# A change to a kernel

A Trainium2 kernel in Tile. Each change is traced through the code before it is run; then its result is given, and at the end why.

## The inputs

From the reference program:

~~~python
kernel_name = 'mk_gnn_ffn_d2_gnn_r8_338f13'
~~~

The reference program's inputs, by name, type and shape:

~~~text
x: float32 [6250, 256]
src: int32 [106250]
dst: int32 [106250]
edge_attr_256: float32 [106250, 256]
edge_weight: float32 [106250]
L0_gnn_u: float32 [1, 256]
L0_gnn_W1: float32 [512, 256]
L0_gnn_b1: float32 [256]
L0_gnn_W2: float32 [512, 256]
L0_gnn_b2: float32 [256]
L0_ffn_W_gat: float32 [256, 16]
L0_ffn_att_src: float32 [4, 4]
L0_ffn_att_dst: float32 [4, 4]
L0_ffn_b_gat: float32 [16]
L0_ffn_ln_gamma: float32 [16]
L0_ffn_ln_beta: float32 [16]
L0_ffn_W1: float32 [4, 256, 512]
L0_ffn_b1: float32 [4, 512]
L0_ffn_W2: float32 [4, 512, 256]
L0_ffn_b2: float32 [4, 256]
L0_ffn_edge_index: int32 [2, 131072]
L1_gnn_Wp: float32 [128, 256]
L1_gnn_bp: float32 [128]
L1_gnn_W1: float32 [256, 128]
L1_gnn_b1: float32 [256]
L1_gnn_W2: float32 [256, 128]
L1_gnn_b2: float32 [256]
L1_ffn_sW1: float32 [256, 256]
L1_ffn_sb1: float32 [256]
L1_ffn_sW2: float32 [256, 128]
L1_ffn_sb2: float32 [128]
L1_ffn_sW3: float32 [128, 256]
L1_ffn_sb3: float32 [256]
L1_ffn_eW1: float32 [4, 256, 128]
L1_ffn_eb1: float32 [4, 128]
L1_ffn_eW2: float32 [4, 128, 64]
L1_ffn_eb2: float32 [4, 64]
L1_ffn_eW3: float32 [4, 64, 256]
L1_ffn_eb3: float32 [4, 256]
L1_ffn_gW: float32 [256, 4]
L1_ffn_gb: float32 [4]
~~~

## The kernel

This version passes the check below. Parts that the changes do not touch are left out, as marked.

~~~python
from contextlib import ExitStack
import concourse.bass as bass
import concourse.tile as tile
from concourse import mybir
from concourse.bass import IndirectOffsetOnAxis
from concourse._compat import with_exitstack
F32 = mybir.dt.float32
I32 = mybir.dt.int32
AF = mybir.ActivationFunctionType
OP = mybir.AluOpType
AX = mybir.AxisListType
PSUM = bass.MemoryType.PSUM
DRAM = bass.MemoryType.DRAM
P = 128
EPS = 1e-5
BIG = 2.0**127
def spread(n):
    cuts = [n] if n % 16 == 0 else [n // 16 * 16, n]
    return list(zip([0, *cuts[:-1]], cuts))
@with_exitstack
def general_path(ctx: ExitStack, tc: tile.TileContext, a: dict, out: bass.AP):
    nc = tc.nc
    N, D = a["x"].shape
    T = -(-N // P)
    NP = T * P
# ... lines 26 to 37 left out
    G = 8
# ... lines 39 to 45 left out
    PD = a["L1_gnn_Wp_T"].shape[1]
# ... lines 47 to 49 left out
    assert PD == P and S2 == P and a["L1_ffn_eW1"].shape[2] == P and X == 4 and NX == 4
    V, SC, TE, GP, SY = nc.vector, nc.scalar, nc.tensor, nc.gpsimd, nc.sync
    const = ctx.enter_context(tc.tile_pool(name="const", bufs=1))
    dram = ctx.enter_context(tc.tile_pool(name="dram", bufs=1, space=DRAM))
    jp = const.tile([P, P], I32, name="jp")
    GP.iota(jp, pattern=[[1, P]], base=0, channel_multiplier=-1)
    ident = const.tile([P, P], F32, name="ident")
    V.tensor_scalar(ident, jp, 0.0, None, op0=OP.is_equal)
    before = const.tile([P, P], F32, name="before")
    V.tensor_scalar(before, jp, 0.0, None, op0=OP.is_lt)
    trash_i = const.tile([P, 1], I32, name="trash_i")
    GP.iota(trash_i, pattern=[[1, 1]], base=NP, channel_multiplier=1)
# ... lines 62 to 87 left out
    y_dram = dram.tile([NP, D], F32, name="y_dram")
    hp_dram = dram.tile([NP, PD], F32, name="hp_dram")
    gat_dram = dram.tile([NP, HX + 2 * H], F32, name="gat_dram")
    WS = D + 1
    sum0 = [dram.tile([ROWS, WS], F32, name=f"sum0_{k}") for k in range(K1)]
    sum1 = [dram.tile([ROWS, PD], F32, name=f"sum1_{k}") for k in range(K1)]
# ... lines 94 to 96 left out
    for tables, w in ((sum0, WS), (sum1, PD)):
# ... lines 98 to 163 left out
    def gather(dst, table, idx):
        GP.indirect_dma_start(
            out=dst, out_offset=None, in_=table[0:NP, :],
            in_offset=IndirectOffsetOnAxis(ap=idx, axis=0),
        )
    def scatter(table, idx, src, add=True):
        more = {"compute_op": OP.add} if add else {}
        GP.indirect_dma_start(
# ... lines 172 to 180 left out
    edges = ctx.enter_context(tc.tile_pool(name="edges", bufs=1))
    src1 = edges.tile([P, T1], I32, name="src1")
# ... lines 183 to 185 left out
    with tc.tile_pool(name="ix", bufs=1) as ix:
# ... lines 187 to 190 left out
        V.tensor_copy(src1, wrapped_source(ix, raw_s, T1))
        dst1, bad1, away1 = destinations(edges, ix, raw_d, T1)
    groups1 = [(g, min(G, T1 - g)) for g in range(0, T1, G)]
# ... lines 194 to 198 left out
    ):
        wcat = wp.tile([P, 2, 2, D], F32, name="wcat")
        for i, n in enumerate(("L0_gnn_W1", "L0_gnn_W2")):
# ... lines 202 to 204 left out
        y_nodes = nodes(y_dram)
# ... lines 206 to 223 left out
    ):
        w1b = load_rows(wp, "w1b", a["L0_gnn_W1"][D : 2 * D, :])
        hbuf = [wp.tile([P, 2, WS], F32, name=f"h{i}") for i in range(4)]
        for h in hbuf:
            V.memset(h[:, :, D:WS], 1.0)
        ea_src = a["edge_attr_256"][0 : C1 * P, :].rearrange("(p t) d -> p t d", t=C1)
        def load_group(gi):
            g0, n = groups1[gi]
# ... lines 232 to 239 left out
            yg = wk.tile([P, G, D], F32, name="yg", bufs=3)
            for j in range(n):
                gather(yg[:, j, :], y_dram, src1[:, g0 + j : g0 + j + 1])
            return ea, yg
        ahead = load_group(0)
        for gi, (g0, n) in enumerate(groups1):
            ea, yg = ahead
            if gi + 1 < len(groups1):
# ... lines 248 to 250 left out
            V.tensor_tensor(
                eq[:, :n, :], pr[:, :n, :],
                dst1[:, g0 : g0 + n].unsqueeze(2).to_broadcast([P, n, P]), op=OP.is_equal,
            )
            scatter_rows(wk, eq, dst1, bad1, away1, g0, n, row1[:, g0 : g0 + n])
            for j in range(0, n, 2):
# ... lines 257 to 269 left out
                V.tensor_add(hs[:, :m, :], ph[:, :m, :], yg[:, j : j + m, :])
                h = hbuf[(g0 + j) // 2 % len(hbuf)]
# ... lines 272 to 281 left out
    with tc.tile_pool(name="gat", bufs=1) as gat:
        rows0 = gat.tile([P, T, RW], F32, name="rows0")
        gtab = gat.tile([P, T, HX + 2 * H], F32, name="gtab")
        with (
            tc.tile_pool(name="w2", bufs=1) as wp,
            tc.tile_pool(name="n2", bufs=2) as wk,
            tc.tile_pool(name="pt2", bufs=2, space=PSUM) as pst,
            tc.tile_pool(name="p2", bufs=2, space=PSUM) as psm,
        ):
# ... lines 291 to 296 left out
            for b in range(NB):
# ... lines 298 to 308 left out
                V.tensor_mul(
                    parts[0][:, :, 0:D], parts[0][:, :, 0:D],
                    cnt.unsqueeze(2).to_broadcast([P, TB, D]),
# ... lines 312 to 361 left out
    ):
        src2 = ip.tile([P, C2], I32, name="src2")
        at2 = ip.tile([P, C2], I32, name="at2")
        with tc.tile_pool(name="ix3", bufs=1) as ix:
            raw_s = ix.tile([P, C2], I32, name="raw_s")
            raw_d = ix.tile([P, C2], I32, name="raw_d")
            for i, r in enumerate((raw_s, raw_d)):
# ... lines 369 to 374 left out
        def load_group3(g0):
            sg = wk.tile([P, G, GW], F32, name="sg", bufs=3)
            dg = wk.tile([P, G, RW], F32, name="dg", bufs=3)
            for j in range(G):
                gather(sg[:, j, :], gat_dram, src2[:, g0 + j : g0 + j + 1])
            for j in range(G):
                gather(dg[:, j, :], soft[(g0 + j) % K2], at2[:, g0 + j : g0 + j + 1])
            return sg, dg
        ahead = load_group3(0)
        for g0 in range(0, C2, G):
# ... lines 385 to 389 left out
            V.tensor_tensor(
                eq, pr, dst2[:, g0 : g0 + G].unsqueeze(2).to_broadcast([P, G, P]),
# ... lines 392 to 421 left out
            V.tensor_mul(
                pay.rearrange("p g (x h) -> p g x h", h=H),
                sg[:, :, 0 : HX + H].rearrange("p g (x h) -> p g x h", h=H),
                ex[:, :, 0, :].unsqueeze(2).to_broadcast([P, G, X + 1, H]),
            )
            acc = dg[:, :, 2 * H :]
            V.tensor_mul(
                acc.rearrange("p g (x h) -> p g x h", h=H),
                acc.rearrange("p g (x h) -> p g x h", h=H),
                ex[:, :, 1, :].unsqueeze(2).to_broadcast([P, G, X + 1, H]),
# ... lines 432 to 438 left out
    def route(pool, s, g):
# ... lines 440 to 445 left out
        for k in range(4):
            V.memset(rank[:, :, k], float(3 - k))
            for j in range(4):
                if j < k:
                    V.tensor_add(rank[:, :, k], rank[:, :, k], c[j, k])
                elif j > k:
# ... lines 452 to 464 left out
        for i in range(2):
            V.tensor_mul(sel[i], sel[i], top[i].unsqueeze(2).to_broadcast([P, T, 4]))
        V.tensor_add(g, sel[0], sel[1])
    with tc.tile_pool(name="n4", bufs=1) as wk:
# ... lines 469 to 472 left out
        for b in range(NB):
# ... lines 474 to 486 left out
            for k in range(K2):
                acc = A[:, k, :, 2 * H :].rearrange("p t (x h) -> p t x h", h=H)
                V.tensor_mul(
                    acc, acc, d[:, k, :, :].unsqueeze(2).to_broadcast([P, TB, X + 1, H])
# ... lines 491 to 497 left out
            V.tensor_mul(
                ag[:, sl, :].rearrange("p t (x h) -> p t x h", h=H),
                s[:, :, 0:HX].rearrange("p t (x h) -> p t x h", h=H),
                s[:, :, HX:].unsqueeze(2).to_broadcast([P, TB, X, H]),
# ... lines 502 to 508 left out
        V.tensor_sub(ag, ag, mu.unsqueeze(2).to_broadcast([P, T, HX]))
# ... lines 510 to 515 left out
        V.tensor_mul(ag, ag, mu.unsqueeze(2).to_broadcast([P, T, HX]))
# ... lines 517 to 552 left out
                    py = psy.tile([P, D], F32, name="py")
# ... lines 554 to 566 left out
    ):
# ... lines 568 to 575 left out
        for b in range(NB):
            xn = layer_norm(wk, b * TB, TB)
            hp = wk.tile([P, TB, PD], F32, name="hp")
            for i in range(TB):
# ... lines 580 to 582 left out
                pm = psm.tile([P, PD], F32, name="pm")
                mm(pm, lambda c: xt[:, c * P : (c + 1) * P], lambda c: wpt[:, c, :])
                h = wk.tile([P, PD], F32, name="h")
# ... lines 586 to 588 left out
                ht = wk.tile([P, PD], F32, name="ht")
# ... lines 590 to 600 left out
    ):
        def load_group7(gi):
            g0, n = groups1[gi]
            hg = wk.tile([P, G, PD], F32, name="hg", bufs=3)
            for j in range(n):
                gather(hg[:, j, :], hp_dram, src1[:, g0 + j : g0 + j + 1])
            return hg
        ahead = load_group7(0)
        for gi, (g0, n) in enumerate(groups1):
            hg = ahead
            if gi + 1 < len(groups1):
# ... lines 612 to 620 left out
            for j in range(0, n, 4):
                m = min(4, n - j)
                pe = psm.tile([P, 4, PD], F32, name="pe")
                for i in range(m):
                    TE.matmul(
                        pe[:, i, :], eq[:, j + i, :], hg[:, j + i, :], start=True, stop=True
                    )
                es = wk.tile([P, 4, PD], F32, name="es", bufs=4)
# ... lines 629 to 637 left out
    ):
# ... lines 639 to 644 left out
        for b in range(NB):
            sl = slice(b * TB, (b + 1) * TB)
            parts = []
            for k in range(K1):
                s = wk.tile([P, TB, PD], F32, name=f"s{k}")
# ... lines 650 to 654 left out
            for i in range(TB):
                t = b * TB + i
                gt = wk.tile([P, PD], F32, name="gt")
# ... lines 658 to 673 left out
        V.tensor_sub(lg, lg, m.unsqueeze(2).to_broadcast([P, T, NX]))
# ... lines 675 to 677 left out
        V.tensor_mul(lg, lg, m.unsqueeze(2).to_broadcast([P, T, NX]))
# ... lines 679 to 730 left out
                py = psy.tile([P, D], F32, name="py")
# ... lines 732 to 736 left out
                    py = psy.tile([P, D], F32, name="py")
# ... lines 738 to 748 left out
def kernel_body(ctx: ExitStack, tc: tile.TileContext, a: dict, out: bass.AP):
    nc = tc.nc
    N, D = a["x"].shape
    T = -(-N // P)
    NP = T * P
# ... lines 754 to 766 left out
    G = 8
    G1 = 6
    NG = CW // G1
    NT = G1 // 2
    NR = CW // NT
# ... lines 772 to 779 left out
    PD = a["L1_gnn_Wp_T"].shape[1]
# ... lines 781 to 783 left out
    assert PD == P and S2 == P and a["L1_ffn_eW1"].shape[2] == P and X == 4 and NX == 4
    assert E1 >= WE and NR == len(QUARTERS) == 2 * NG and LAST < P
    KA, KB, KT, KM, NK = 640, 544, 848, 596.0, 12
    NW, NS = 96, 256 * P * N // E1
    assert C2 % 8 == 0 and KA % P == 0 and P % G == 0 and N <= 8192 - P and T >= NK
    V, SC, TE, GP, SY = nc.vector, nc.scalar, nc.tensor, nc.gpsimd, nc.sync
# ... lines 790 to 800 left out
    with ExitStack() as fast:
        const = fast.enter_context(tc.tile_pool(name="const", bufs=1))
        dram = fast.enter_context(tc.tile_pool(name="dram", bufs=1, space=DRAM))
# ... lines 804 to 809 left out
        with tc.tile_pool(name="numbers", bufs=1) as numbers:
            jp = numbers.tile([P, P], I32, name="jp")
            GP.iota(jp, pattern=[[1, P]], base=0, channel_multiplier=-1)
            V.tensor_scalar(ident, jp, 0.0, None, op0=OP.is_equal)
            jn = numbers.tile([P, P], I32, name="jn")
            GP.iota(jn, pattern=[[1, P]], base=0, channel_multiplier=0)
# ... lines 816 to 818 left out
            GP.iota(pid_i, pattern=[[1, 1]], base=0, channel_multiplier=1)
# ... lines 820 to 830 left out
        edges = fast.enter_context(tc.tile_pool(name="edges", bufs=1))
        src1 = edges.tile([P, T, NR, NT], I32, name="src1")
# ... lines 833 to 903 left out
        y_dram = dram.tile([NP, D], F32, name="y_dram")
        hp_dram = dram.tile([NP, PD], F32, name="hp_dram")
        gat_dram = dram.tile([NP, HX + 2 * H], F32, name="gat_dram")
        WS = D + 1
# ... lines 908 to 947 left out
        def gather(dst, table, idx):
            GP.indirect_dma_start(
                out=dst, out_offset=None, in_=table[0:NP, :],
                in_offset=IndirectOffsetOnAxis(ap=idx, axis=0),
            )
        def load_windows(b):
# ... lines 954 to 962 left out
            V.tensor_copy(
                flat3(src1[:, sl, :, :]), wrapped_source(wix, flat3(raw_s), [P, TB, CW])
# ... lines 965 to 977 left out
            for k, (lo, hi) in enumerate(QUARTERS):
# ... lines 979 to 992 left out
        def chunk(q):
            return [(k, t) for k in (q, q + NG) for t in range(NT)]
        def of_chunk(v, q):
            return v[:, q:NR:NG]
        def equal(pool, w, q):
            eq = pool.tile([P, G1 * P], F32, name="eq")
            found, at = {}, 0
            for k in (q, q + NG):
# ... lines 1001 to 1004 left out
                V.tensor_tensor(
                    found[k], lane[:, None, lo * Q : hi * Q].to_broadcast([P, NT, n]),
                    dst1[:, w, k, :].unsqueeze(2).to_broadcast([P, NT, n]), op=OP.is_equal,
# ... lines 1008 to 1092 left out
        y_nodes = nodes(y_dram)
        gtab = gat.tile([P, T, GW], F32, name="gtab")
        a_dst = gat.tile([P, T, H], F32, name="a_dst")
        with ExitStack() as layer:
# ... lines 1097 to 1113 left out
            groups1 = [(w, g) for w in range(T) for g in range(NG)]
            def load_attr(q):
                w, g = groups1[q]
                ea = wea.tile([P, G1, D], F32, name="ea")
# ... lines 1118 to 1127 left out
            ):
                wcat = w0.tile([P, 2, 2, D], F32, name="wcat")
                for i, n in enumerate(("L0_gnn_W1", "L0_gnn_W2")):
# ... lines 1131 to 1143 left out
                    )
                    for i in range(t1 - t0):
                        t = t0 + i
                        xn = wk.tile([P, D], F32, name="xn")
                        SC.activation(
                            xn, x_all[:, t, :], AF.Identity, bias=off[:, i : i + 1],
                            scale=rs[:, i : i + 1],
                        )
                        xt = wk.tile([P, D], F32, name="xt")
                        transposed(pst, xt, xn)
                        pm = psm.tile([P, 2, D], F32, name="pm")
                        mm(pm, lambda c: xt[:, c * P : (c + 1) * P], lambda c: wcat[:, c, :, :])
                        yb = wk.tile([P, D], F32, name="yb")
                        V.tensor_add(yb, pm[:, 0, :], b1)
                        SC.activation(b_all[:, t, :], pm[:, 1, :], AF.Copy)
                        SY.dma_start(y_nodes[:, t, :], yb)
                    if t1 == TB:
                        for w in range(TB):
                            count_below(w)
                        find_starts(psq, 0)
                    if b == 1:
                        b2, w1b, w2b, wg, att_s, att_d = load_weights()
                        load_windows(0)
                    if 2 <= b <= 3:
                        make_keys(ix, b - 2)
                    if b >= 4:
                        ahead[b - 4] = load_attr(b - 4)
            with (
                tc.tile_pool(name="e1", bufs=2) as wk,
                tc.tile_pool(name="y0", bufs=1) as wy,
                tc.tile_pool(name="pt1", bufs=2, space=PSUM) as pst,
                tc.tile_pool(name="ph1", bufs=3, space=PSUM) as psh,
                tc.tile_pool(name="pe1", bufs=1, space=PSUM) as pse,
# ... lines 1177 to 1183 stand in the diff
                    for b in range(4)
# ... lines 1185 to 1199 stand in the diff
                        for n in (q + 1, q + 2):
                            if n < len(groups1) and n not in ahead:
                                ahead[n] = load_attr(n)
                        equals[q] = equal(wk, *groups1[q])
                    ea = ahead[q]
                    et[k] = wk.tile([P, 2, D], F32, name="et", bufs=4)
                    transposed(
                        pst, et[k].rearrange("p j d -> p (j d)"),
                        ea[:, j : j + 2, :].rearrange("p j d -> p (j d)"), 4,
                    )
                def hidden(k):
                    q, j = pairs[k]
                    ph = psh.tile([P, 2, D], F32, name="ph")
                    e = et.pop(k)
                    for i in range(2):
                        mm(
# ... lines 1216 to 1222 stand in the diff
                        SC.activation(h[:, :, D:WS], ones[:, 0:G1].unsqueeze(2), AF.Copy)
                    SC.activation(h[:, j : j + 2, 0:D], y, AF.Relu)
                def add_up(q):
                    w, g = groups1[q]
                    if g == 0:
                        sums[w] = pse.tile([P, WS], F32, name="pe")
                    h, eq = hbuf[q % 2], equals.pop(q)
                    for j in reversed(range(NT)):
                        for i, k in ((1, g + NG), (0, g)):
                            lo, hi = quarters(w, k)
                            if hi - lo == 4:
                                TE.matmul(
                                    sums[w], eq[k][:, j, :], h[:, i * NT + j, :],
                                    start=g == 0 and j == NT - 1 and i == 1,
                                    stop=g == NG - 1 and j == 0 and i == 0,
                                )
                                continue
                            for b in range(lo, hi):
                                at = slice((b - lo) * Q, (b - lo + 1) * Q)
                                TE.matmul(
                                    sums[w][b * Q : (b + 1) * Q, :], eq[k][:, j, at],
                                    h[:, i * NT + j, :], start=g == 0 and j == NT - 1,
                                    stop=g == last_of[b] and j == 0,
                                )
                def end_of(w):
                    pe = sums.pop(w)
                    rc = wk.tile([P, 1], F32, name="rc")
                    V.tensor_scalar(rc, pe[:, D:WS], 1.0, None, op0=OP.max)
                    V.reciprocal(rc, rc)
                    ag = wk.tile([P, D], F32, name="o")
                    V.tensor_scalar(ag, pe[:, 0:D], rc, None, op0=OP.mult)
                    V.tensor_add(b_all[:, w, :], b_all[:, w, :], b2)
                    yield
# ... lines 1256 to 1274 left out
                    pg = psm.tile([P, D], F32, name="pt")
                    mm(
                        pg[:, 0:HX], lambda c: b_all[:, w, c * P : (c + 1) * P],
                        lambda c: wg[:, c, :],
                    )
                    hb = wk.tile([P, HX], F32, name="hb")
                    SC.activation(hb, pg[:, 0:HX], AF.Copy)
                    pa = wk.tile([P, HX], F32, name="pa")
                    for v, dst in ((att_s, gtab[:, w, HX + H :]), (att_d, a_dst[:, w, :])):
                        V.tensor_mul(pa, hb, v)
                        V.tensor_reduce(
                            dst, pa.rearrange("p (h x) -> p h x", h=H), axis=AX.X, op=OP.add
                        )
                    V.tensor_copy(
                        gtab[:, w, 0:HX].rearrange("p (x h) -> p x h", h=H),
                        hb.rearrange("p (h x) -> p x h", h=H),
                    )
                    if w % TB == TB - 1:
                        yield
                        sl = slice(w - TB + 1, w + 1)
                        SC.dma_start(nodes(gat_dram)[:, sl, :], gtab[:, sl, :])
                def background():
                    for b in range(1, NB):
                        for w in range(b * TB, (b + 1) * TB):
                            count_below(w)
                            yield
                        find_starts(psm, b)
                        yield
                        load_windows(b)
                        yield
                        if b == 1:
                            count_good()
                            yield
                        for k in range((b - 1) * 18, min(b * 18, KT // 8)):
# ... lines 1309 to 1333 stand in the diff
                    if k % (NPC * NG) == 0 and k:
                        work.append(end_of(k // (NPC * NG) - 1))
                    if k == len(pairs) - 1:
                        work.append(end_of(T - 1))
                while work:
                    for n in list(work):
                        if next(n, work) is work:
                            work.remove(n)
        sums = attention.enter_context(tc.tile_pool(name="sums", bufs=1))
        acc = sums.tile([P, T, HV], F32, name="acc")
        count = sums.tile([P, T], F32, name="count")
        V.memset(count, 0.0)
        weights = fast.enter_context(tc.tile_pool(name="ew", bufs=1, side="right"))
        ew = weights.tile([P, T1], F32, name="ew")
        experts = fast.enter_context(ExitStack())
        w5 = experts.enter_context(tc.tile_pool(name="w5", bufs=2, side="right"))
        n5 = experts.enter_context(tc.tile_pool(name="n5", bufs=2, side="right"))
# ... lines 1351 to 1357 stand in the diff
            units, starts = [], {}
            for t0 in range(0, T - 1, 8):
                t1 = min(t0 + 8, T) if t0 + 9 < T else T
                for e in range(X):
                    starts[len(units)] = e
                    units += [(e, t, min(2, T - t)) for t in range(t0, t1, 2)]
            follows = dict(zip(starts, list(starts)[1:]))
            b1 = w5.tile([P, X, NF], F32, name="b1", bufs=1)
            with nc.allow_non_contiguous_dma(reason="a bias, one element a partition"):
                SY.dma_start(b1, a["L0_ffn_b1"].rearrange("e (f p) -> p e f", p=P))
            weights, hidden, sent = {}, {}, {}
            def load(u0):
                e = starts[u0]
                loaded = (
                    load_rows(w5, "w1", a["L0_ffn_W1"][e]),
                    load_rows(w5, "w2", a["L0_ffn_W2"][e]),
                    bcast_row(w5, "b2", a["L0_ffn_b2"][e]),
                )
                for u in range(u0, follows.get(u0, len(units))):
                    weights[u] = loaded
            def first(u, f0):
                e, t0, n = units[u]
                if f0 == 0:
                    hidden[u] = n5.tile([P, NF, 2, P], F32, name="hh")
                ph = psh.tile([P, 2, 2, P], F32, name="ph")
                for f in (f0, f0 + 1):
                    mm(
                        ph[:, f - f0, :n, :], lambda c: weights[u][0][:, c, f * P : (f + 1) * P],
                        lambda c: moving(t0, n, c),
                    )
                for f in (f0, f0 + 1):
                    SC.activation(
                        hidden[u][:, f, :n, :], ph[:, f - f0, :n, :], AF.Gelu,
                        bias=b1[:, e, f : f + 1],
                    )
                newest[0] = hidden[u][:, f0, 0, 0:1]
            def second(u, i):
                e, t0, n = units[u]
                if i == 0:
                    sent[u] = psy.tile([P, 2, D], F32, name="py")
                py = sent[u]
                mm(
                    py[:, i, :], lambda f: hidden[u][:, f, i, :],
                    lambda f: weights[u][1][:, f, :], NF,
                )
                if i == n - 1:
                    sent[u] = n5.tile([P, 2, D], F32, name="ys")
                    V.tensor_tensor(
                        sent[u][:, :n, :], py[:, :n, :],
                        weights[u][2][:, None, :].to_broadcast([P, n, D]), op=OP.add,
                    )
                    SY.dma_start(
                        nodes(y1_dram[t0 // 2])[:, 0:n, e * D : (e + 1) * D],
                        sent.pop(u)[:, :n, :],
                    )
                    hidden.pop(u)
                    for t in range(t0, t0 + n):
                        written[t] += 1
            load(0)
            for f in range(0, NF, 2):
                first(0, f)
                yield
            for u in range(len(units)):
                if u in follows:
                    load(follows[u])
                for i in range(2):
                    if i < units[u][2]:
                        second(u, i)
                        yield
                    if u + 1 < len(units):
                        first(u + 1, 2 * i)
                        yield
        def advance(queue, n):
# ... lines 1431 to 1436 stand in the diff
            tc.tile_pool(name="n2", bufs=1) as n2,
            tc.tile_pool(name="w6", bufs=1) as w6,
            tc.tile_pool(name="n6", bufs=2) as n6,
            tc.tile_pool(name="e3", bufs=2) as wk,
            tc.tile_pool(name="pa3", bufs=2, space=PSUM) as psa,
            tc.tile_pool(name="po3", bufs=1, space=PSUM) as pso,
            tc.tile_pool(name="px3", bufs=1, space=PSUM) as psx,
        ):
            rest = n2.tile([P, T, H], F32, name="rest")
            V.tensor_copy(part[:, 0, :, :], a_dst)
            V.tensor_sub(rest, a_dst, part[:, 0, :, :])
            V.tensor_copy(part[:, 1, :, :], rest)
            V.tensor_sub(rest, rest, part[:, 1, :, :])
            V.tensor_copy(part[:, 2, :, :], rest)
            px = psx.tile([P, P + 2 * G * HV], F32, name="px")
            lanes = px[:, 0:P]
            V.tensor_copy(lanes, lane)
            lane64 = n2.tile([P, T], BF16, name="lane64")
            V.tensor_scalar(lane64, lane[:, 0:T], 64.0, None, op0=OP.add)
            NA = KA // G
            HG = G // 2
            rows, near, got, pas, zs, pps, Bs, pos = {}, {}, {}, {}, {}, {}, {}, {}
            def groups(g):
                rb = wk.tile([P, G, P], BF16, name="rb")
# ... lines 1461 to 1473 stand in the diff
                if half == 0:
                    if g not in rows:
                        rows[g] = groups(g)
                    if g + 1 < NA:
                        rows[g + 1] = groups(g + 1)
                    V.tensor_scalar(rows[g], rows[g], pid, None, op0=OP.is_equal)
                    pas[g] = psa.tile([P, G, NK * H], F32, name="pa")
                for j in range(half * HG, (half + 1) * HG):
                    for i in range(3):
                        TE.matmul(
                            pas[g][:, j, 0 : n * H], rows[g][:, j, :],
                            part[:, i, b0 : b0 + n, :].rearrange("p t h -> p (t h)"),
                            start=i == 0, stop=i == 2,
                        )
                if half == 1:
                    rows.pop(g)
                    near[g] = wk.tile([P, G, NK], F32, name="A", bufs=3)
                    V.tensor_tensor(
                        near[g][:, :, 0:n], lanes[:, None, b0 : b0 + n].to_broadcast([P, G, n]),
                        high[:, g * G : (g + 1) * G].unsqueeze(2).to_broadcast([P, G, n]),
                        op=OP.is_equal,
                    )
            def weigh(g):
                n = near_blocks(g)[1]
                za = wk.tile([P, G, NK, H], F32, name="za", bufs=1)[:, :, 0:n, :]
                V.tensor_mul(
                    za, pas.pop(g)[:, :, 0 : n * H].rearrange("p g (b h) -> p g b h", h=H),
                    near[g][:, :, 0:n].unsqueeze(3).to_broadcast([P, G, n, H]),
                )
                z = wk.tile([P, G, H], F32, name="z")
                V.tensor_reduce(z, za.rearrange("p g b h -> p g h b"), axis=AX.X, op=OP.add)
                V.tensor_add(z, z, got[g][:, :, HV:])
                V.scalar_tensor_tensor(z, z, 0.2, z, op0=OP.mult, op1=OP.max)
                SC.activation(z, z, AF.Exp)
                zs[g] = z
            def spread_out(g, half):
# ... lines 1510 to 1512 left out
                if half == 0:
                    V.tensor_mul(
                        pay.rearrange("p g (x h) -> p g x h", h=H),
                        got.pop(g)[:, :, 0:HV].rearrange("p g (x h) -> p g x h", h=H),
                        zs.pop(g).unsqueeze(2).to_broadcast([P, G, X + 1, H]),
# ... lines 1518 to 1520 left out
                V.tensor_tensor(
                    pps[g, half][:, :, 0:n, :],
                    pay[:, js, :].unsqueeze(2).to_broadcast([P, HG, n, HV]),
                    near[g][:, js, 0:n].unsqueeze(3).to_broadcast([P, HG, n, HV]), op=OP.mult,
                )
                if half == 1:
                    near.pop(g)
                Bs[g, half] = wk.tile([P, HG, P], F32, name="B", bufs=3)
                k = g * G + half * HG
                V.tensor_tensor(
                    Bs[g, half], lanes[:, None, :].to_broadcast([P, HG, P]),
                    low[:, k : k + HG].unsqueeze(2).to_broadcast([P, HG, P]), op=OP.is_equal,
                )
            def add_up(g, half):
# ... lines 1535 to 1538 left out
                B, pp = Bs.pop((g, half)), pps.pop((g, half))
# ... lines 1540 to 1545 left out
                if half == 1:
                    V.tensor_add(acc[:, b0 : b0 + n, :], acc[:, b0 : b0 + n, :], po)
                    pos.pop(g)
            def count_last(k):
                b = wk.tile([P, G, P], BF16, name="b", bufs=1)
                V.tensor_tensor(
                    b, lanes[:, None, :].to_broadcast([P, G, P]),
                    low[:, k : k + G].unsqueeze(2).to_broadcast([P, G, P]), op=OP.is_equal,
                )
                q = wk.tile([P, G, T], BF16, name="q", bufs=1)
                V.tensor_tensor(
                    q, lane64[:, None, :].to_broadcast([P, G, T]),
                    high[:, k : k + G].unsqueeze(2).to_broadcast([P, G, T]), op=OP.is_equal,
                )
                pc = psy.tile([P, 2, D], F32, name="py")[:, 0, :]
# ... lines 1561 to 1563 left out
            z_last = n2.tile([P, T, H], F32, name="z_last")
# ... lines 1565 to 1573 left out
            def last_edges():
                one = n2.tile([P, 1], F32, name="one")
# ... lines 1576 to 1578 left out
                pl = psy.tile([P, 2, D], F32, name="py")[:, 0, 0:GW]
                TE.matmul(pl, pick, gtab[:, T - 1, :], start=True, stop=True)
                last = n2.tile([P, GW], F32, name="last")
# ... lines 1582 to 1585 left out
                big = n2.tile([P, 2], F32, name="big")
                for i, v in enumerate((a_dst, gtab[:, :, HV:])):
# ... lines 1588 to 1592 left out
                V.tensor_mul(z_last, z_last, count.unsqueeze(2).to_broadcast([P, T, H]))
# ... lines 1594 to 1600 left out
            bg = bcast_row(n2, "bg", a["L0_ffn_b_gat_T"])
            gamma = bcast_row(n2, "gamma", a["L0_ffn_ln_gamma_T"])
            beta = bcast_row(n2, "beta", a["L0_ffn_ln_beta_T"])
            def gates(t0, n):
                sl = slice(t0, t0 + n)
                def some(name, *shape):
                    return n2.tile([P, 8, *shape], F32, name=name)[:, 0:n]
# ... lines 1608 to 1613 left out
                V.tensor_mul(
                    ag.rearrange("p t (x h) -> p t x h", h=H),
                    acc[:, sl, 0:HX].rearrange("p t (x h) -> p t x h", h=H),
                    den.unsqueeze(2).to_broadcast([P, n, X, H]),
# ... lines 1618 to 1620 left out
                mu = n2.tile([P, 8], F32, name="mu")[:, 0:n]
                V.tensor_reduce(mu, ag, axis=AX.X, op=OP.add)
                V.tensor_scalar(mu, mu, 1.0 / HX, None, op0=OP.mult)
                V.tensor_sub(ag, ag, mu.unsqueeze(2).to_broadcast([P, n, HX]))
# ... lines 1625 to 1632 left out
                V.tensor_mul(ag, ag, mu.unsqueeze(2).to_broadcast([P, n, HX]))
# ... lines 1634 to 1642 left out
                V.tensor_tensor(
                    ge, s.unsqueeze(2).to_broadcast([P, n, X, X]),
                    s.unsqueeze(3).to_broadcast([P, n, X, X]), op=OP.is_ge,
# ... lines 1646 to 1658 left out
                V.tensor_tensor(
                    sel, rank.unsqueeze(2).to_broadcast([P, n, 2, X]),
# ... lines 1661 to 1663 left out
                V.tensor_mul(pick, sel, s.unsqueeze(2).to_broadcast([P, n, 2, X]))
# ... lines 1665 to 1673 left out
                V.tensor_mul(pick, sel, top.unsqueeze(3).to_broadcast([P, n, 2, X]))
# ... lines 1675 to 1697 left out
            def node_values(ws):
# ... lines 1699 to 1701 left out
                for i, w in enumerate(ws):
                    for e in range(X):
                        V.scalar_tensor_tensor(
                            x_all[:, w, :], ys.pop((w, e)), gate[:, w, e : e + 1], x_all[:, w, :],
# ... lines 1706 to 1721 left out
                for i, w in enumerate(ws):
# ... lines 1723 to 1731 left out
                    pt = psy.tile([P, 2, D], F32, name="py")[:, 0, :]
# ... lines 1733 to 1738 left out
                    ph = psy.tile([P, 2, D], F32, name="py")[:, 0, 0:P]
# ... lines 1740 to 1743 left out
                for w in ws:
                    py = psy.tile([P, 2, D], F32, name="py")
                    TE.transpose(py[:, 0, 0:P], hts[w], ident)
                    mm(py[:, 1, :], lambda c: hts[w], lambda c: w1t, 1)
                    hp = n6.tile([P, PD], F32, name="hp")
# ... lines 1749 to 1752 left out
            src_of, dst_of = (
                v.rearrange("p w a t -> p (w a t)")[:, 0:T1] for v in (src1, dst1)
            )
            NC = -(-T1 // P)
            from_i = n2.tile([P, NC], I32, name="from_i")
            from_n = n2.tile([P, NC], F32, name="from_n")
            def edge_columns():
                GP.iota(from_i, pattern=[[P, NC]], base=0, channel_multiplier=1)
# ... lines 1761 to 1790 left out
                        pt = psy.tile([P, 2, D], F32, name="py")[:, 0, 0:n]
# ... lines 1792 to 1812 left out
            def run(some, tables):
                for item in list(some):
                    if item[1] == tables:
                        item[1] = next(item[0], None)
                        if item[1] is None:
                            some.remove(item)
            def start_steps():
                if not routing and waiting:
                    t0, n = waiting.pop(0)
                    routing.append([gates(t0, n), False])
                w = done["begun"]
                can = min(done["gates"], done["loads"]) - w
                if not begun and (can >= 2 or can == 1 and w == T - 1):
                    ws = list(range(w, min(w + 2, T)))
                    done["begun"] += len(ws)
                    begun.append(ws)
                    steps.append([node_values(ws), False])
            def slot(n=1):
                if n and (k < NA or k == NA + 5 or slots[0] % 5 == 0):
                    advance(layers, n)
                slots[0] += 1
                run(steps, False)
                load_outputs()
                start_steps()
            def tables():
                for some in (steps, routing):
                    run(some, True)
            def complete(t1):
                while ends and ends[0] <= t1:
                    waiting.append((passed[0], ends[0] - passed[0]))
                    passed[0] = ends.pop(0)
            passed, slots = [0], [0]
            last_columns = list(range(KB, KT, G))
            counted = False
            for k in range(NA + 5):
                if k == 1:
                    own_edges()
# ... lines 1850 to 1863 stand in the diff
                if there in range(NA):
# ... lines 1865 to 1870 stand in the diff
                if k < NA:
                    fetch(k, 6)
                if now in range(NA):
                    score(now, 1)
                run(routing, False)
                slot(int(k < 62))
                if there in range(NA):
                    spread_out(there, 1)
                for _ in range(2):
                    if last_columns:
                        count_last(last_columns.pop(0))
                if not last_columns and not counted:
                    routing.append([last_edges(), False])
                    counted = True
                if counted and 0 <= before < NA:
                    complete(near_blocks(before + 1)[0] if before + 1 < NA else T)
            k = NA + 5
            while layers or steps or routing or waiting or done["begun"] < T:
                slot()
                tables()
                run(routing, False)
        experts.close()
        attention.close()
        BT = 4
        small = T - T % BT - 2 * BT
        blocks = [(t, BT) for t in range(0, small, BT)]
        blocks += [(t, 2) for t in range(small, T - 3, 2)] + [(t, 1) for t in range(T - 3, T)]
        with (
            tc.tile_pool(name="w8", bufs=1, side="right") as wp,
            tc.tile_pool(name="e7", bufs=2) as wk,
            tc.tile_pool(name="pe7", bufs=2, space=PSUM) as pse,
            tc.tile_pool(name="p7", bufs=1, space=PSUM) as psm,
            tc.tile_pool(name="ph9", bufs=2, space=PSUM) as psh,
            tc.tile_pool(name="py9", bufs=2, space=PSUM) as psy,
            tc.tile_pool(name="px9", bufs=1, space=PSUM) as psx,
        ):
# ... lines 1907 to 1936 left out
            for g2 in g2s:
                GP.memset(g2[last, :, :, :], 1.0)
# ... lines 1939 to 1948 left out
            GP.memset(nothing, 0.0)
# ... lines 1950 to 1973 left out
            def gates2(b):
# ... lines 1975 to 1979 left out
                V.tensor_sub(s, s, m.unsqueeze(2).to_broadcast([P, n, NX]))
# ... lines 1981 to 1985 left out
                V.tensor_mul(score, s, m.unsqueeze(2).to_broadcast([P, n, NX]))
                V.tensor_copy(s, score)
                ge = area(2 * NQ, q * NX).rearrange("p (n k j) -> p n k j", k=NX, j=NX)
                V.tensor_tensor(
                    ge, s.unsqueeze(2).to_broadcast([P, n, NX, NX]),
                    score.unsqueeze(3).to_broadcast([P, n, NX, NX]), op=OP.is_ge,
# ... lines 1992 to 2006 left out
                V.tensor_tensor(
                    sel, rank.unsqueeze(2).to_broadcast([P, n, 2, NX]),
# ... lines 2009 to 2011 left out
                V.tensor_mul(pick, sel, score.unsqueeze(2).to_broadcast([P, n, 2, NX]))
# ... lines 2013 to 2022 left out
                V.tensor_mul(pick, sel, share.unsqueeze(3).to_broadcast([P, n, 2, NX]))
# ... lines 2024 to 2028 left out
            def experts2(b):
# ... lines 2030 to 2059 left out
                    if e + 1 < NX:
                        first(e + 1)
                        yield
                    then(e)
                    yield
                while b not in routed:
                    yield
                for i in range(n):
                    t = t0 + i
                    for some in ((-1, 0), (1, 2), (3,)):
                        py = psy.tile([P, 2, D], F32, name="py")
                        for k, e in enumerate(some):
                            if e < 0:
                                mm(py[:, k, :], lambda c: h2[:, i, :], lambda c: sw3[:, c, :], 1)
                            else:
                                mm(
                                    py[:, k, :], lambda c: g2[:, e, i, :],
                                    lambda c: ew3[:, e, :], 1,
                                )
                        for k, e in enumerate(some):
                            if e < 0:
                                V.tensor_add(x_all[:, t, :], x_all[:, t, :], py[:, k, :])
                            else:
                                V.scalar_tensor_tensor(
                                    x_all[:, t, :], py[:, k, :], gate[:, t, e : e + 1],
                                    x_all[:, t, :], op0=OP.mult, op1=OP.add,
                                )
                        if some[0] > 0:
                            yield
                for ps, tt, rows in node_parts(out, t0, t0 + n):
                    SY.dma_start(rows, x_all[ps, tt, :])
            groups2 = [range(t, min(t + G1, T1)) for t in range(0, T1, G1)]
            src_of, dst_of = (
                v.rearrange("p w a t -> p (w a t)")[:, 0:T1] for v in (src1, dst1)
# ... lines 2094 to 2100 stand in the diff
                equals[k] = wk.tile([P, G1, NW], F32, name="eq", bufs=3)
                for j, t in enumerate(groups2[k]):
                    V.tensor_scalar(
                        equals[k][:, j, :], lanes[:, 0:NW], dst_of[:, t : t + 1],
                        ew[:, t : t + 1], op0=OP.is_equal, op1=OP.mult,
                    )
            def add_up(k):
                hg, eq = gathered.pop(k), equals.pop(k)
                for j, t in enumerate(groups2[k]):
                    n0 = first_node(t)
                    for b, (t0, n) in enumerate(blocks):
                        lo, hi = max(n0, t0 * P), min(n0 + NW, (t0 + n) * P)
                        if lo >= hi:
                            continue
                        if b not in sums:
                            sums[b] = pse.tile([P, BT * P], F32, name="pe")
                            TE.matmul(
                                sums[b][:, 0 : n * P], ident, nothing[:, 0 : n * P],
                                start=True, stop=False,
                            )
                        after = first_node(t + 1) if t + 1 < T1 else NP
                        TE.matmul(
                            sums[b][:, lo - t0 * P : hi - t0 * P], hg[:, j, :],
                            eq[:, j, lo - n0 : hi - n0], start=False,
                            stop=after >= (t0 + n) * P,
                        )
                        if after >= (t0 + n) * P:
                            complete.append(b)
            def roots(b):
                n = blocks[b][1]
                root = wk.tile([P, BT, P], F32, name="gt")[:, 0:n, :]
                pe = sums.pop(b)[:, 0 : n * P].rearrange("p (w k) -> p w k", k=P)
                SC.activation(root, pe, AF.Sqrt)
                return [(b, i, root) for i in range(n)]
            complete, ends, coming, routes, layers, routed = [], [], [], [], [], set()
            ended = [0] * len(blocks)
            def step_ends(k):
                for item in list(ends):
                    if next(item[1], ends) is ends:
                        ends.remove(item)
                        b = item[0]
                        ended[b] += 1
                        if ended[b] == blocks[b][1]:
                            routes.append(gates2(b))
                            layers.append(experts2(b))
                if coming and (k % 2 or coming[0][0] * BT >= small):
# ... lines 2147 to 2153 stand in the diff
            k = 0
            while k < len(groups2) or complete or coming or ends or routes or layers:
                if k + AHEAD < len(groups2):
                    fetch(k + AHEAD)
                if k + 1 < len(groups2):
                    weights_of(k + 1)
                if k < len(groups2):
                    add_up(k)
                advance(layers, 1)
                step_ends(k)
                if k >= LATE:
                    advance(layers, 1)
                    advance(routes, 1)
                while complete:
                    coming += roots(complete.pop(0))
                advance(routes, 1)
                advance(layers, 2)
                if k >= LATE:
                    step_ends(k)
                k += 1
        with (
            tc.tile_pool(name="chk", bufs=1) as wk,
            tc.tile_pool(name="pchk", bufs=1, space=PSUM) as psm,
        ):
            pg = psm.tile([P, NB + 7], F32, name="pg")
            TE.matmul(pg[:, 0 : NB + 1], ones, good[:, 0 : NB + 1], start=True, stop=True)
            TE.matmul(pg[:, NB + 1 :], ones, good2, start=True, stop=True)
            n = wk.tile([P, NB + 7], F32, name="n")
            V.tensor_copy(n, pg)
            miss = wk.tile([P, 4], F32, name="miss")
            V.tensor_reduce(miss[:, 0:1], n[:, 0:NB], axis=AX.X, op=OP.add)
            V.tensor_tensor(miss[:, 0:1], miss[:, 0:1], n[:, NB : NB + 1], op=OP.not_equal)
            for i in range(2):
                k = NB + 1 + 2 * i
# ... lines 2188 to 2206 left out
def kernel(**inputs):
# ... lines 2208 to 2215 left out
    for name, a in inputs.items():
# ... lines 2217 to 2221 left out
        elif name in _BY_EXPERT:
# ... lines 2223 to 2234 left out
~~~

## The check

Each version is built for the chip and then run in the instruction-level simulator with its race detector on. The run must end, and the outputs must be finite and agree with the reference within bounds. A version can fail by a data race, a semaphore race, a deadlock, NaN or inf, wrong values, a read of memory that it has not written, or a refusal by the build. The simulator fills memory that was never written with NaN and refuses most reads of bytes that still belong to an earlier tile. Tile gives a tile its slot at its first write; tiles of one tag take their slots in the order in which the code first writes them, while other ready work may be reordered; a deadlock over slots is found when the kernel is built.

## Change 1, to the kernel above

~~~diff
--- before.py
+++ after.py
@@ -1177,7 +1177,6 @@
                 tc.tile_pool(name="p1", bufs=2, space=PSUM) as psm,
             ):
                 hbuf = [wy.tile([P, G1, WS], F32, name=f"h{i}") for i in range(2)]
-                seen = wy.tile([P, 1], F32, name="seen")
                 sources, equals, et, sums = {}, {}, {}, {}
                 last_of = [
                     max(k % NG for k, (lo, hi) in enumerate(QUARTERS) if lo <= b < hi)
@@ -1185,15 +1184,16 @@
                 ]
                 pairs = [(q, j) for q in range(len(groups1)) for j in range(0, G1, 2)]
                 NPC = G1 // 2
-                def load_sources(q, j0, after):
-                    if after >= 0:
-                        p, j = pairs[after]
-                        GP.tensor_copy(seen, hbuf[p % 2][:, j, 0:1])
+                def load_sources(k):
+                    q, j = pairs[k]
                     w, g = groups1[q]
-                    if j0 == 0:
-                        sources[q] = wk.tile([P, G1, D], F32, name="yg", bufs=3)
-                    for j, (k, t) in list(enumerate(chunk(g)))[j0 : j0 + 2]:
-                        gather(sources[q][:, j, :], y_dram, src1[:, w, k, t : t + 1])
+                    sources[k] = wk.tile([P, 2, D], F32, name="yg", bufs=3 * NPC)
+                    if NPC <= k < 3 * NPC:
+                        p, i = pairs[k - NPC]
+                        h = hbuf[p % 2][:, i, 0:1]
+                        GP.tensor_copy(sources[k][:, :, 0:1], h.unsqueeze(1).to_broadcast([P, 2, 1]))
+                    for i, (n, t) in enumerate(list(chunk(g))[j : j + 2]):
+                        gather(sources[k][:, i, :], y_dram, src1[:, w, n, t : t + 1])
                 def turn(k):
                     q, j = pairs[k]
                     if j == 0:
@@ -1216,7 +1216,7 @@
                             ph[:, i, :], lambda c: e[:, i, c * P : (c + 1) * P],
                             lambda c: w1b[:, c, :],
                         )
-                    y = sources[q][:, j : j + 2, :]
+                    y = sources.pop(k)
                     V.tensor_add(y, ph, y)
                     h = hbuf[q % 2]
                     if j == 0:
@@ -1309,25 +1309,29 @@
                             yield from sort_steps(k)
                     sorted_edges(psm, wk)
                 work = [background()]
-                for j in range(0, G1, 2):
-                    load_sources(0, j, -1)
+                for k in range(NPC):
+                    load_sources(k)
                 for k in range(3):
                     turn(k)
                 hidden(0)
-                load_sources(1, 0, 0)
+                load_sources(NPC)
                 for k in range(len(pairs)):
                     if k + 3 < len(pairs):
                         turn(k + 3)
                     if k + 1 < len(pairs):
                         hidden(k + 1)
+                    if not k:
+                        for n in range(NPC + 1, 2 * NPC + 1):
+                            load_sources(n)
+                    elif k < NPC:
+                        load_sources(2 * NPC + k)
+                    elif k + 2 * NPC < len(pairs):
+                        load_sources(k + 2 * NPC)
                     q = k // NPC
                     if k % NPC == 0 and q:
                         add_up(q - 1)
                     if k == len(pairs) - 1:
                         add_up(q)
-                    n = (k + 4) // NPC
-                    if n < len(groups1):
-                        load_sources(n, (k + 4) % NPC * 2, k)
                     for n in list(work):
                         if next(n, work) is work:
                             work.remove(n)
@@ -1351,7 +1355,6 @@
         psh = experts.enter_context(tc.tile_pool(name="ph5", bufs=2, space=PSUM))
         psy = experts.enter_context(tc.tile_pool(name="py5", bufs=2, space=PSUM))
         written = [0] * T
-        newest = [None]
         def moving(t0, n, c):
             return b_all[:, t0 : t0 + n, c * P : (c + 1) * P]
         def experts1():
@@ -1431,6 +1434,7 @@
             for _ in range(n):
                 if queue and next(queue[0], queue) is queue:
                     queue.pop(0)
+        newest = [None]
         layers = [experts1()]
         part = sums.tile([P, 3, T, H], BF16, name="part")
         with (
@@ -1461,13 +1465,15 @@
                 low_rows = low_dram[g * G : (g + 1) * G, :].rearrange("c p -> (c p)")
                 SY.dma_start(rb.rearrange("p c k -> p (c k)"), low_rows.partition_broadcast(P))
                 return rb
-            seen = n2.tile([P, 1], F32, name="seen")
             def fetch(g, j0):
                 if j0 == 0:
                     got[g] = wk.tile([P, G, GW], F32, name="sg", bufs=5)
                 if g > 0:
-                    GP.tensor_copy(seen, newest[0])
-                for j in range(j0, min(j0 + 3, G)):
+                    GP.tensor_copy(
+                        got[g][:, j0 : j0 + 2, 0:1],
+                        newest[0].unsqueeze(1).to_broadcast([P, 2, 1]),
+                    )
+                for j in range(j0, j0 + 2):
                     gather(got[g][:, j, :], gat_dram, src2[:, g * G + j : g * G + j + 1])
             def score(g, half):
                 b0, n = near_blocks(g)
@@ -1850,14 +1856,14 @@
                 now, here, there, before = k - 2, k - 3, k - 4, k - 5
                 if 0 <= before < NA:
                     add_up(before, 0)
+                slot()
                 if k < NA:
                     fetch(k, 0)
-                slot()
                 if now in range(NA):
                     score(now, 0)
                 slot()
                 if k < NA:
-                    fetch(k, 3)
+                    fetch(k, 2)
                 if here in range(NA):
                     weigh(here)
                 tables()
@@ -1865,6 +1871,8 @@
                     spread_out(there, 0)
                 run(routing, False)
                 slot()
+                if k < NA:
+                    fetch(k, 4)
                 if 0 <= before < NA:
                     add_up(before, 1)
                 slot()
@@ -2094,7 +2102,7 @@
             )
             gathered, equals, sums = {}, {}, {}
             def fetch(k):
-                gathered[k] = wk.tile([P, G1, PD], F32, name="hg", bufs=11)
+                gathered[k] = wk.tile([P, G1, PD], F32, name="hg", bufs=6)
                 for j, t in enumerate(groups2[k]):
                     gather(gathered[k][:, j, :], hp_dram, src_of[:, t : t + 1])
             def weights_of(k):
@@ -2147,7 +2155,7 @@
                     b, i, root = coming.pop(0)
                     ends.append((b, end_of2(b, i, root)))
             LATE = len(groups2) * 3 // 4
-            AHEAD = 9
+            AHEAD = 4
             for k in range(AHEAD):
                 fetch(k)
             weights_of(0)
~~~

### Trace

1. The diff, in order.
 - Hunk 1 removes the tile `seen` from pool `wy`.
 - Hunk 2 rewrites `load_sources`. There is now one `yg` tile `[P, 2, D]` per pair with 9 buffers, and for pairs 3 to 8 a GpSimd copy from `hbuf` goes into it before the gathers.
 - Hunk 3 makes `hidden` take `sources.pop(k)`.
 - Hunk 4 reschedules the `load_sources` calls.
 - Hunks 5 and 6 move `newest = [None]` down.
 - Hunk 7 removes the second `seen`, and `fetch` now writes two rows of `got[g]` by GpSimd and gathers two rows.
 - Hunks 8 and 9 move the `fetch` calls to j0 = 0, 2, 4 (6 already present).
 - Hunks 10 and 11 set `hg` to 6 buffers and `AHEAD` to 4.

2. Shapes of the new copy in `load_sources`. `hbuf[p % 2][:, i, 0:1]` is `[P, 1]`, `unsqueeze(1)` gives `[P, 1, 1]`, and the broadcast gives `[P, 2, 1]`, equal to `sources[k][:, :, 0:1]`. Both are fp32 in SBUF and partitions come from dim 0. GpSimd may access SBUF, and the Trainium skill forbids it only PSUM. The operand is legal.

3. Index coverage of the gathers. With `G1 = 6`, `NPC = 3`, pairs are (0,0),(0,2),(0,4),(1,0),(1,2),(1,4),(2,0) and so on. `list(chunk(g))[j : j + 2]` gives the two chunk entries at j and j+1, the same columns as rows j and j+1 of the old six-row tile. The shadow of `k` by the old comprehension is avoided by the name `n`. The indices agree.

4. Are all pairs loaded once, and before use? Before the loop: 0, 1, 2, then 3. Trip k=0: 4, 5, 6. Trip 1: `2 * 3 + 1` = 7. Trip 2: 8. Trip 3: `k + 6` = 9. The last load is at k = len−7, giving len−1. `hidden(k + 1)` at trip k needs source k+1, loaded well before. Every pair is covered once.

5. Can the 9 slots of `yg` lock? Tile 9 is first written at trip 3 and needs tile 0 released. Tile 0's readers are the `V.tensor_add` and the Relu activation of `hidden(0)`, both placed earlier in the code. At k=len−7 the distance is likewise 9 tiles back, to a pair whose `hidden` has been issued. No wait on a later instruction arises here.

6. Who writes the `hbuf` bytes that the new copy reads? The question is whether each of pairs 0 to 5 has been through `hidden` when the copy naming it is issued. The writers are in `hidden`: `SC.activation(h[:, :, D:WS], ...)` when j is 0, and `SC.activation(h[:, j : j + 2, 0:D], y, AF.Relu)`. The allocation `hbuf = [wy.tile([P, G1, WS], F32, name=f"h{i}") for i in range(2)]` has no memset after it in the printed lines, which run on without a gap to the definitions of `load_sources` and `hidden`.
 - `load_sources(3)`: reads pair 0, `hbuf[0][:, 0, 0:1]`. `hidden(0)` is the line above it. Written.
 - Trip 0, `load_sources(4)`: reads pair 1, `hbuf[0][:, 2, 0:1]`. `hidden(1)` was just issued by `if k + 1 < len(pairs)`. Written.
 - Trip 0, `load_sources(5)`: reads pair 2, `hbuf[0][:, 4, 0:1]`. `hidden(2)` is issued only at trip 1. The j=0 activation covers column D only, not column 0. Not written.
 - Trip 0, `load_sources(6)`: reads pair 3, `p, i = (1, 0)`, `hbuf[1][:, 0, 0:1]`. `hidden(3)` is issued at trip 2. No write of any part of `hbuf[1]` precedes it.
 - Trip 1, `load_sources(7)`: reads pair 4, row 2 of `hbuf[1]`; `hidden(4)` comes at trip 3.
 - Trip 2, `load_sources(8)`: reads pair 5, row 4 of `hbuf[1]`; `hidden(5)` comes at trip 4.

7. Could Tile turn those reads into waits for the later Relu? Dependencies are tracked from the access history in traced order, so an earlier-traced read becomes the party that the later write waits for, not the reverse. Could another generator call `hidden` early? `background()` is advanced only at the end of a trip, and the printed start has `turn(0..2)` and `hidden(0)` alone. So four copies read bytes that this program has not yet written under that name. The old code named `pairs[after]` with `after = k`, a pair whose `hidden` had run, so it had no such read.

8. Does overwriting save it? The gathers later replace column 0 of `sources[k]`, so the values would not reach the outputs. The read itself is still performed: it meets NaN fill, or bytes of an earlier tile in the space of `wy`, which the simulator refuses. For `hbuf[1]` the tile has not even had its first write, so it has no slot from one either. The build could therefore stop on it in another manner, though no printed line shows how.

9. `newest`. `experts1()` is a generator whose `first` assigns `newest[0]` only when advanced; the list now exists before `layers = [experts1()]`. At k=0 the `slot()` calls advance it, and `fetch` with g=0 skips the copy, so `newest[0]` is an operand by k=1. Its shape `[P, 1]` becomes `[P, 2, 1]` as in step 2. It names bytes written by the Gelu activation just issued, so the source is valid.

10. `fetch` coverage: j0 of 0, 2, 4 and 6, each gathering two rows, fills the 8 rows of `sg`. The copies write column 0 of rows j0 and j0+1 before the gathers over the same bytes, and Tile orders that write after write. `weigh` reads `got[g]` two trips or more later in the code. This closes.

11. `hg`: at trip k `fetch(k + 4)` makes live tiles k to k+4, five of 6 buffers, and `gathered.pop(k)` comes after. The four prefetches fit too. Space falls from 11 buffers to 6.

12. Weighing. Shapes, slots, coverage and the last two phases close. The reads in step 6 happen on every schedule in the first three trips of the edge loop, starting with row 4 of `hbuf[0]` and a wholly unwritten `hbuf[1]`. A build-time stop or NaN reported on the way are the neighbouring labels. The forecast is a read of memory that was never written.

Verdict before the run: it reads memory that it has not written, or goes out of bounds (chance of passing: 7 in 100).

### Result

The version read memory that it had not written, or went out of bounds.

~~~text
RuntimeError: Attempt to read data for sbuf tensor h0_1283 (id: 288) accessed memory that's uninitialized
~~~

## Trying a fix

Step 6 found it: `h0` is `hbuf[0]`, and its unwritten read is `load_sources(5)` taking row 4 for pair 2. Loads 6 to 8 repeat the slip on `hbuf[1]`. Each copy must name the newest pair already through `hidden`: 0, 1, 1, 1, 2, 3 for loads 3 to 8.

~~~diff
--- before.py
+++ after.py
@@ -1190,5 +1190,5 @@
                     sources[k] = wk.tile([P, 2, D], F32, name="yg", bufs=3 * NPC)
                     if NPC <= k < 3 * NPC:
-                        p, i = pairs[k - NPC]
+                        p, i = pairs[min(k - NPC, max(1, k - 2 * NPC + 1))]
                         h = hbuf[p % 2][:, i, 0:1]
                         GP.tensor_copy(sources[k][:, :, 0:1], h.unsqueeze(1).to_broadcast([P, 2, 1]))
~~~

With `NPC` 3, loads 4 to 6 name pair 1, load 7 pair 2 and load 8 pair 3, each issued just after that pair's `hidden`, so the Relu of the named row precedes the copy. Load order, the nine `yg` buffers and the gathers stay, and no space is added. The build already accepted the slots. What remains is a later fault in the reworked `fetch`, hidden so far; its counts close on paper. Chance of passing: 85 in 100.

The patched version passed the check.

The run confirms that the one changed index ends the unwritten reads, and that no later fault showed in the simulator; the patched version was not run on a chip. The patch cures the fault and keeps the load order and all nine `yg` buffers. Loads 4 to 6 now share pair 1, so loads 5 and 6 wait for no pair of their own. Naming the newest pair was a choice for the pacing: any pair already through `hidden` would have ended the unwritten read. The trip schedule in the edge loop was another place to mend. Hunks 7 to 11 were not tested alone.

## Why change 1 failed

The rule is part of the check: for a copy like this one, bytes must be written before they are read. A pacing copy is a real read, and Tile orders accesses as traced, so it cannot wait for a write that the code issues later. Before the change, `pairs[after]` with `after` equal to `k` protected these lines.

On a chip (not run) the copied value is harmless: the gathers rewrite column 0 of both rows afterwards, in Tile's order. Only the checker objects; the pacing is lost.

The trace in hindsight. The forecast rested on the real cause. Step 6 decided it, by following loads 3 to 8 against the `hidden` calls, and step 7 holds in its count of four early copies. The message agrees with load 5 being the first bad read. It settles the doubt in step 8: the program was built and the simulator stopped on uninitialized bytes. Step 8's remark on a build stop for `hbuf[1]` was a guess about the builder. Step 3 calls the old loop over `chunk(g)` a comprehension; it is a `for` statement, and the old `load_sources` had no parameter `k` to shadow, so nothing turns on it. Step 12 names no second fault, and the patched version, with only the index changed, showed none.

To carry over. When a dummy copy is added to pace loads, list for each load which write produces the exact column it reads, and check that this write is issued earlier in the code, above all in the prologue trips.
